# A change to a kernel

A Trainium2 kernel in raw Bass. Each change is traced through the code before it is run; then its result is given, and at the end why.

## The inputs

From the reference program:

~~~python
kernel_name = 'mk_xattn_seq_d1_seqx_r4_f74cc1'
~~~

The reference program's inputs, by name, type and shape:

~~~text
x: float32 [128, 128, 256]
ctx_1024: float32 [128, 128, 256]
mask_BxSxS2_fk0: float32 [128, 128, 128]
L0_xattn_Wq: float32 [256, 256]
L0_xattn_bq: float32 [256]
L0_xattn_Wk: float32 [256, 256]
L0_xattn_bk: float32 [256]
L0_xattn_Wv: float32 [256, 256]
L0_xattn_bv: float32 [256]
L0_xattn_Wo: float32 [256, 256]
L0_xattn_bo: float32 [256]
L0_xattn_Wg: float32 [256, 256]
L0_xattn_bg: float32 [256]
L0_xattn_W1: float32 [1024, 256]
L0_xattn_b1: float32 [1024]
L0_xattn_W2: float32 [256, 1024]
L0_xattn_b2: float32 [256]
L0_xattn_g1: float32 [256]
L0_xattn_be1: float32 [256]
L0_xattn_g2: float32 [256]
L0_xattn_be2: float32 [256]
~~~

## The kernel

This version passes the check below. Parts that the changes do not touch are left out, as marked.

~~~python
from contextlib import ExitStack
import concourse.bass as bass
from concourse import mybir
ALU = mybir.AluOpType
ACT = mybir.ActivationFunctionType
F32 = mybir.dt.float32
F32R = mybir.dt.float32r
I32 = mybir.dt.int32
P = 128
EPS = 1e-5
MASKED = 1e9
LOWEST = -3.0e38
RSQRT_SEED = float(0x5F3759DF)
NEWTON_STEPS = 3
TICKS = 13
TURN_LAG = 3
UP_TICKS = (0, 1, 2, 7)
HIDDEN_TICKS = (1, 2, 3, 8)
DOWN_TICKS = (9, 10, 11, 12)
VALUE_LAG = 5
def later(g):
    return not (isinstance(g, int) and g == 0)
def head_of(c, h):
    return 8 * (h // 2) + 2 * c + h % 2
def xattn_block(nc, x, memory, mask, wqT, wkT, wvT, woT, wgT, w1T, w2T,
                bq, bk, bv, bo, bg, b1, b2, g1, be1, g2, be2, identity, parity, out):
    B, S, D = x.shape
    FF = w1T.shape[1]
    H = 16
    HD = D // H
    GB = 2
    GROUPS = B // GB
    ROWS = GB * S
    KT = D // P
    FT = FF // P
    CH = 4
    CPB = H // CH
    CHUNKS = GB * CPB
    HJ = FT // 2
    SLOT = 32
# ... lines 41 to 45 left out
    with ExitStack() as ctx:
        def sb(name, shape, dt=F32):
            return ctx.enter_context(nc.sbuf_tensor(name, shape, dt))
        def bank(name):
            return ctx.enter_context(nc.psum_tensor(name, [P, 512], F32))
        def sem(name):
            return ctx.enter_context(nc.semaphore(name))
        ident = sb("ident", [P, P])
        par = sb("par", [P, 2])
        g1c, be1c = sb("g1c", [P, KT]), sb("be1c", [P, KT])
        g2c, be2c = sb("g2c", [P, KT]), sb("be2c", [P, KT])
        be1w = sb("be1w", [P, KT, P])
        bqc, bkc, b1c = sb("bqc", [P, KT]), sb("bkc", [P, KT]), sb("b1c", [P, FT])
        bvw, bow, bgw, b2w = (sb(n, [P, D]) for n in ("bvw", "bow", "bgw", "b2w"))
        stage = sb("stage", [P, FT * D])
        weights = {}
        for n, cols in (("q", KT * D), ("k", KT * D), ("v", KT * D), ("o", KT * D), ("g", KT * D),
                        ("1", KT * FF), ("2", FT * D)):
            weights[n] = (sb(f"w{n}_hi", [P, cols], F32R), sb(f"w{n}_lo", [P, cols], F32R))
        def tiles(n, k):
            return [w[:, :].rearrange("p (k n) -> p k n", k=k) for w in weights[n]]
# ... lines 67 to 76 left out
        q_stack = sb("q_stack", [P, CPB, KT, ROWS], F32R)
        k_stack = sb("k_stack", [P, CPB, KT * GB, 2, S], F32R)
        v_aug = sb("v_aug", [P, GB, H, SLOT])
        mask_in, mask_bias = sb("mask_in", [P, GB, S]), sb("mask_bias", [P, GB, S])
        scores = sb("scores", [P, CHUNKS, CH, S])
        row_max = sb("row_max", [P, CHUNKS, CH])
        carrier = sb("carrier", [P, CHUNKS])
        probs = sb("probs", [P, CPB, CH * S])
# ... lines 85 to 96 left out
        c1_5 = sb("c1_5", [P, GB])
# ... lines 98 to 103 left out
        score_ps = [bank("score_ps0"), bank("score_ps1")]
        turn_ps = [bank("turn_ps0"), bank("turn_ps1")]
        value_ps = bank("value_ps")
        ffn_ps = bank("ffn_ps")
        work = [bank("work_ps0"), bank("work_ps1")]
        by_tile = [w[:, :].rearrange("p (k r) -> p k r", k=KT) for w in work]
        by_seq = [w[:, :].rearrange("p (b n) -> p b n", b=GB) for w in work]
        const_loaded, stage_loaded = sem("const_loaded"), sem("stage_loaded")
        folded, split_hi, split_lo = sem("folded"), sem("split_hi"), sem("split_lo")
        shift_ready, shift_added = sem("shift_ready"), sem("shift_added")
        ones_set, be1w_set = sem("ones_set"), sem("be1w_set")
        x_loaded, mem_loaded, mask_loaded = sem("x_loaded"), sem("mem_loaded"), sem("mask_loaded")
# ... lines 116 to 121 left out
        zeros_set = sem("zeros_set")
# ... lines 123 to 137 left out
        def stages_before(i):
            if isinstance(i, int):
                return min(max(i + 1, 0), GROUPS), min(max(i - 1, 0), GROUPS)
            return i + 1, i - 1
        def run(eng, iteration, ahead=2):
            def peeled(i):
                iteration(i, *(0 <= g < GROUPS for g in (i + 2, i + 1, i, i - 1, i - 2)))
            for i in range(-2, 3):
                peeled(i)
            with eng.Fori(3, GROUPS - ahead) as i:
                iteration(i, True, True, True, True, True)
            for i in range(GROUPS - ahead, GROUPS + 2):
                peeled(i)
        SETUP = (("q", wqT, KT), ("k", wkT, KT), ("v", wvT, KT), ("o", woT, KT), ("g", wgT, KT),
                 ("1", w1T, KT), ("2", w2T, FT))
        STACK_DMAS = 6
        SHIFTED = "qkv1"
        CONSTS = 13
        block = ctx.enter_context(nc.Block())
        @block.sync
        def _(sp):
            sp.dma_start(stage[:, 0:KT * D].rearrange("p (k n) -> p k n", k=KT),
                         wqT.rearrange("(k p) n -> p k n", p=P)).then_inc(stage_loaded, 16)
            sp.dma_start(x_in[:], x_rows[0]).then_inc(x_loaded, 16)
            sp.dma_start(ident[:], identity).then_inc(const_loaded, 16)
            sp.dma_start(par[:], parity).then_inc(const_loaded, 16)
            for dst, src in ((g1c, g1), (be1c, be1), (g2c, g2), (be2c, be2), (bqc, bq), (bkc, bk),
                             (b1c, b1)):
                sp.dma_start(dst[:], src).then_inc(const_loaded, 16)
            for dst, src in ((bvw, bv), (bow, bo), (bgw, bg), (b2w, b2)):
                sp.dma_start(dst[:], src.rearrange("(a d) -> a d", a=1).broadcast_to([P, D])
                             ).then_inc(const_loaded, 16)
            sp.dma_start(mask_in[:], mask_rows[0]).then_inc(mask_loaded, 16)
            sp.dma_start(mem_in[:], mem_cols[0]).then_inc(mem_loaded, 16)
            sp.dma_start(x_res[:], x_rows[0]).then_inc(xres_loaded, 16)
            for n, (name, src, k) in enumerate(SETUP):
                if n == 0:
                    continue
                sp.wait_ge(split_lo, n)
                cols = k * src.shape[1]
                sp.dma_start(stage[:, 0:cols].rearrange("p (k n) -> p k n", k=k),
                             src.rearrange("(k p) n -> p k n", p=P)).then_inc(stage_loaded, 16)
            def known(i, low, high):
                return not isinstance(i, int) or low <= i < high
            def iteration(i, norm, front, attn_, out_, ffn):
                if front:
                    sp.wait_ge(q_split, i + 2)
                    sp.wait_ge(k_split, i + 2)
                    for r in range(CPB):
                        if later(i + 1):
                            sp.wait_ge(scores_ready, CHUNKS * i + CPB + r + 1)
                        part = slice(32 * r, 32 * r + 32)
                        for j, (qs, ks) in enumerate(((1, 0), (0, 1), (0, 0))):
                            term = slice(32 * j, 32 * j + 32)
                            sp.dma_start(q_stack[term, r].bitcast(F32), q[qs][part].bitcast(F32)).then_inc(stacked[r], 16)
                            sp.dma_start(k_stack[term, r].bitcast(F32), kk[ks][part].bitcast(F32)).then_inc(stacked[r], 16)
                if known(i, 1, GROUPS):
                    sp.wait_ge(resid_ready, i)
                    sp.dma_start(x_res[:], x_rows[i]).then_inc(xres_loaded, 16)
                if known(i, -1, GROUPS - 2):
                    sp.wait_ge(bias_ready, i + 2)
                    sp.dma_start(mask_in[:], mask_rows[i + 2]).then_inc(mask_loaded, 16)
                if known(i, 0, GROUPS - 1):
                    sp.wait_ge(mem_split, i + 1)
                    sp.dma_start(mem_in[:], mem_cols[i + 1]).then_inc(mem_loaded, 16)
                if known(i, -2, GROUPS - 3):
                    sp.wait_ge(ln1_ready, i + 3)
                    sp.dma_start(x_in[:], x_rows[i + 3]).then_inc(x_loaded, 16)
                if ffn:
                    sp.wait_ge(y_summed, i - 1)
                    sp.dma_start(out_rows[i - 2], y[:]).then_inc(y_stored, 16)
            run(sp, iteration, ahead=3)
            sp.wait_ge(y_stored, 16 * GROUPS)
        @block.scalar
        def _(act):
            act.wait_ge(const_loaded, 16 * CONSTS)
            for k in range(KT):
                last = act.activation(be1w[:, k, :], ident[:], ACT.Identity, bias=be1c[:, k:k + 1],
                                      scale=0.0)
            last.then_inc(be1w_set, 1)
            def split_high(src, dst, ready, count, free, freed, done):
                act.wait_ge(ready, count)
                if freed is not None:
                    act.wait_ge(free, freed)
                act.activation(dst[:], src, ACT.Copy).then_inc(done, 1)
            def iteration(i, norm, front, attn_, out_, ffn):
                for t in range(TICKS):
                    if ffn and t in UP_TICKS:
                        g, n = i - 2, UP_TICKS.index(t)
                        act.wait_ge(hid_ready, HJ * g + n + 1)
                        if n >= 2 or later(g):
                            act.wait_ge(hid_split, HJ * g + n - 1)
                        for j in range(2):
                            last = act.activation(hid[:, n % 2, j, :], ffn_ps[:, j * ROWS:(j + 1) * ROWS],
                                                  ACT.Relu, bias=b1c[:, 2 * n + j:2 * n + j + 1])
                        last.then_inc(hid_relu, 1)
                    if out_ and t == 1:
                        g = i - 1
                        split_high(by_tile[0], attnT[0], attnT_ready, g + 1, proj_ready,
                                   g if later(g) else None, attnT_hi)
                    if front and t == 1:
                        g = i + 1
                        split_high(by_tile[1], xT[0], x_turned, g + 1, v_ready,
                                   g if later(g) else None, x_hi)
                    if attn_ and t in (9, 12):
                        b = 0 if t == 9 else 1
                        act.wait_ge(attended, CHUNKS * i + CPB * (b + 1))
                        if later(i):
                            act.wait_ge(attn_turned, GB * i + b - 1)
                        act.activation(attn_aug[:, b, :], value_ps[:, :], ACT.Copy).then_inc(attn_copied, 1)
                    if attn_ and 0 <= t - TURN_LAG < CHUNKS:
                        k = t - TURN_LAG
                        act.wait_ge(scores_turned, CHUNKS * i + k + 1)
                        if k >= CPB or later(i):
                            act.wait_ge(attended, CHUNKS * i + k - CPB + 1)
                        act.activation(probs[:, k % CPB, :], turn_ps[k % 2][:, :], ACT.Exp
                                       ).then_inc(probs_ready, 1)
                    if out_ and t == 11:
                        g = i - 1
                        split_high(by_tile[1], zT[0], z_turned, g + 1, hid_ready,
                                   HJ * g if later(g) else None, z_hi)
                    if front and t == 3:
                        g = i + 1
                        act.wait_ge(q_ready, g + 1)
                        if later(g):
                            act.wait_ge(scores_ready, CHUNKS * i + CPB)
                        for k in range(KT):
                            last = act.activation(q[0][:, k, :], by_tile[1][:, k, :], ACT.Identity,
                                                  bias=bqc[:, k:k + 1])
                        last.then_inc(q_high, 1)
                    if front and t == 4:
                        g = i + 1
                        act.wait_ge(k_ready, g + 1)
                        if later(g):
                            act.wait_ge(k_split, g)
                        for k in range(KT):
                            last = act.activation(
                                k_full[:, GB * k:GB * (k + 1), :].rearrange("p b s -> p (b s)"),
                                by_tile[0][:, k, :], ACT.Identity, bias=bkc[:, k:k + 1])
                        last.then_inc(k_copied, 1)
            act.wait_ge(shift_added, 4)
            run(act, iteration)
        @block.vector
        def _(dve):
            dve.memset(c1_5[:], 1.5)
            dve.memset(q_stack[96:P].rearrange("p r k n -> p (r k n)").bitcast(F32), 0.0)
            dve.memset(k_stack[96:P].rearrange("p r k e s -> p (r k e s)").bitcast(F32), 0.0
                       ).then_inc(zeros_set, 1)
            dve.memset(v_aug[:], 1.0).then_inc(ones_set, 1)
            dve.wait_ge(const_loaded, 16 * CONSTS)
            gains = {"q": g1c, "k": g1c, "v": g1c, "1": g2c}
            n_fold = n_shift = 0
            for n, (name, src, k) in enumerate(SETUP):
                cols = src.shape[1]
                view = stage[:, 0:k * cols].rearrange("p (k n) -> p k n", k=k)
                dve.wait_ge(stage_loaded, 16 * (n + 1))
                if name in SHIFTED:
                    n_shift += 1
                    dve.wait_ge(shift_ready, n_shift)
                    if name == "q":
                        dve.scalar_tensor_tensor(out=bqc[:], in0=work[0][:, 0:KT], scalar=1.0, in1=bqc[:],
                                                 op0=ALU.mult, op1=ALU.add).then_inc(folded, 1)
                        n_fold += 1
                        dve.wait_ge(folded, n_fold)
                        dve.tensor_scalar(bqc[:], bqc[:], HD ** -0.5, None, ALU.mult).then_inc(shift_added, 1)
                    else:
                        dst, cnt = {"k": (bkc, KT), "v": (bvw, D), "1": (b1c, FT)}[name]
                        dve.tensor_tensor(dst[:], work[0][:, 0:cnt], dst[:], ALU.add).then_inc(shift_added, 1)
                    for j in range(k):
                        last = dve.tensor_scalar(view[:, j, :], view[:, j, :], gains[name][:, j:j + 1],
                                                 HD ** -0.5 if name == "q" else 1.0, ALU.mult, ALU.mult)
                    last.then_inc(folded, 1)
                    n_fold += 1
                    dve.wait_ge(folded, n_fold)
                hi, lo = weights[name]
                flat = stage[:, 0:k * cols]
                dve.tensor_copy(hi[:], flat).then_inc(split_hi, 1)
                dve.wait_ge(split_hi, n + 1)
                dve.tensor_tensor(lo[:], flat, hi[:], ALU.subtract).then_inc(split_lo, 1)
            dve.tensor_tensor(bow[:], bow[:], bgw[:], ALU.add).then_inc(shift_added, 1)
            def layer_norm_stats(g, src, stats, mv, var, nhalf, half, rstd, sems):
                stats_done, mean_done, var_done, half_done, seed_done = sems
                for b in range(GB):
                    last = dve.bn_stats(stats[:, b, :], src[:, b, :])
                last.then_inc(stats_done, 1)
                dve.wait_ge(ones_set, 1)
                dve.wait_ge(stats_done, g + 1)
                for b in range(GB):
                    last = dve.bn_aggr(mv[:, b, :], stats[:, b, :])
                last.then_inc(mean_done, 1)
                dve.wait_ge(mean_done, g + 1)
                dve.tensor_scalar(var[:], mv[:, :, 1], EPS, None, ALU.add).then_inc(var_done, 1)
                dve.tensor_scalar(nhalf[:], mv[:, :, 1], EPS, -0.5, ALU.add, ALU.mult)
                dve.wait_ge(var_done, g + 1)
                dve.tensor_scalar(half[:], var[:].bitcast(I32), 1, None, ALU.logical_shift_right
                                  ).then_inc(half_done, 1)
                dve.wait_ge(half_done, g + 1)
                dve.tensor_scalar(rstd[:].bitcast(I32), half[:], -1.0, RSQRT_SEED, ALU.mult, ALU.add
                                  ).then_inc(seed_done, 1)
            def layer_norm_apply(g, src, mv, rstd, rstd_done, dst, free, done):
                dve.wait_ge(rstd_done, g + 1)
                if later(g):
                    dve.wait_ge(free, g)
                for b in range(GB):
                    last = dve.tensor_scalar(dst[:, b, :], src[:, b, :], mv[:, b, 0:1],
                                             rstd[:, b:b + 1], ALU.subtract, ALU.mult)
                last.then_inc(done, 1)
            def split_low(src, halves, high, count, done):
                dve.wait_ge(high, count)
                dve.tensor_tensor(halves[1][:], src, halves[0][:], ALU.subtract).then_inc(done, 1)
            def iteration(i, norm, front, attn_, out_, ffn):
                for t in range(TICKS):
# ... lines 350 to 363 left out
                    if out_ and t in (0, 1):
# ... lines 365 to 371 left out
                        dve.tensor_tensor(attn[:, b, :].rearrange("p (h e) -> p h e", h=H),
                                          heads[:, :, 0:HD],
                                          den_inv[:, b, :].unsqueeze(2).broadcast_to([P, H, HD]),
                                          ALU.mult).then_inc(attn_normed, 1)
                    if ffn and t in HIDDEN_TICKS:
                        g, n = i - 2, HIDDEN_TICKS.index(t)
# ... lines 378 to 382 left out
                        split_low(by_tile[0], attnT, attnT_hi, i, attnT_split)
                    if front and t == 2:
                        split_low(by_tile[1], xT, x_hi, i + 2, x_split)
                    if front and t == 4:
                        g = i + 1
                        dve.wait_ge(q_high, g + 1)
                        for k in range(KT):
# ... lines 390 to 443 left out
                            dve.wait_ge(proj_ready, i)
                        dve.tensor_copy(memT[0][:], mem_in[:]).then_inc(mem_hi, 1)
                        split_low(mem_in[:], memT, mem_hi, i + 1, mem_split)
                    if norm and t == 11:
                        layer_norm_apply(i + 2, x_in, mv1, rstd1, ln1_rstd, xhat, x_turned, ln1_ready)
                    if ffn and t == 12:
                        g = i - 2
# ... lines 451 to 453 left out
                            dve.wait_ge(y_stored, 16 * g)
                        dve.tensor_tensor(y[:], ffn_ps[:, :].rearrange("p (b n) -> p b n", b=GB),
                                          resid_b2[:], ALU.add).then_inc(y_summed, 1)
            dve.wait_ge(shift_added, 5)
            dve.wait_ge(ones_set, 1)
            run(dve, iteration)
        @block.gpsimd
        def _(pool):
            pool.wait_ge(shift_added, 5)
            def inverse_root(g, newton, var_half, rstd, seed_done, step_done, done):
                pool.wait_ge(seed_done, g + 1)
                steps = (4 * NEWTON_STEPS - 1) * g
                for n in range(NEWTON_STEPS):
                    if n:
                        pool.wait_ge(step_done, steps + 4 * n)
                    pool.tensor_tensor(newton[:], rstd[:], rstd[:], ALU.mult).then_inc(step_done, 1)
                    pool.wait_ge(step_done, steps + 4 * n + 1)
                    pool.tensor_tensor(newton[:], newton[:], var_half[:], ALU.mult).then_inc(step_done, 1)
                    pool.wait_ge(step_done, steps + 4 * n + 2)
                    pool.tensor_tensor(newton[:], newton[:], c1_5[:], ALU.add).then_inc(step_done, 1)
                    pool.wait_ge(step_done, steps + 4 * n + 3)
                    last = pool.tensor_tensor(rstd[:], rstd[:], newton[:], ALU.mult)
                    last.then_inc(step_done if n < NEWTON_STEPS - 1 else done, 1)
            def iteration(i, norm, front, attn_, out_, ffn):
                for t in range(TICKS):
                    if attn_ and t < CHUNKS:
                        pool.wait_ge(scores_masked, CHUNKS * i + t + 1)
                        pool.tensor_tensor(scores[:, t], scores[:, t],
                                           row_max[:, t, :].unsqueeze(2).broadcast_to([P, CH, S]),
                                           ALU.subtract).then_inc(scores_shifted, 1)
                    if ffn and t in HIDDEN_TICKS:
                        g, n = i - 2, HIDDEN_TICKS.index(t)
                        pool.wait_ge(hid_hi, HJ * g + n + 1)
                        pool.tensor_tensor(hT[1][:, 2 * n:2 * n + 2, :], hid[:, n % 2],
                                           hT[0][:, 2 * n:2 * n + 2, :], ALU.subtract
                                           ).then_inc(hid_split, 1)
                    if norm and t == 9:
                        inverse_root(i + 2, newton1, nhalf1, rstd1, ln1_seed, ln1_step, ln1_rstd)
                    if out_ and t == 8:
                        inverse_root(i - 1, newton2, nhalf2, rstd2, ln2_seed, ln2_step, ln2_rstd)
                    if out_ and t == 4:
                        pool.wait_ge(xres_loaded, 16 * i)
                        pool.tensor_tensor(x_res[:], x_res[:],
                                           bow[:, :].unsqueeze(1).broadcast_to([P, GB, D]),
                                           ALU.add).then_inc(xres_biased, 1)
                    if ffn and t == 0:
                        g = i - 2
                        pool.wait_ge(resid_ready, g + 1)
                        if later(g):
                            pool.wait_ge(y_summed, g)
                        pool.tensor_tensor(resid_b2[:], resid[:],
                                           b2w[:, :].unsqueeze(1).broadcast_to([P, GB, D]),
                                           ALU.add).then_inc(resid_biased, 1)
            run(pool, iteration)
        @block.tensor
        def _(pe):
            pe.wait_ge(const_loaded, 16 * CONSTS)
            pe.wait_ge(be1w_set, 1)
            n_shift = 0
            for n, (name, src, k) in enumerate(SETUP):
                if name not in SHIFTED:
                    continue
                cols = src.shape[1]
                view = stage[:, 0:k * cols].rearrange("p (k n) -> p k n", k=k)
                pe.wait_ge(stage_loaded, 16 * (n + 1))
                if n_shift:
                    pe.wait_ge(shift_added, n_shift)
                shift = be2c if name == "1" else be1c
                if name == "v":
                    for j in range(k):
                        last = pe.matmul(work[0][:, 0:D], be1w[:, j, :], view[:, j, :], start=(j == 0),
                                         stop=(j == k - 1))
                else:
                    for m in range(cols // P):
                        for j in range(k):
                            last = pe.matmul(work[0][:, m:m + 1], view[:, j, m * P:(m + 1) * P],
                                             shift[:, j:j + 1], start=(j == 0), stop=(j == k - 1))
                last.then_inc(shift_ready, 1)
                n_shift += 1
            def product(dst, pairs, start=True, stop=True, **more):
                n = len(pairs)
                for j, (lhs, rhs) in enumerate(pairs):
                    pe.matmul(dst, lhs[1], rhs[0], start=start and j == 0, stop=False, **more)
                    pe.matmul(dst, lhs[0], rhs[1], start=False, stop=False, **more)
                    last = pe.matmul(dst, lhs[0], rhs[0], start=False, stop=stop and j == n - 1, **more)
                return last
            def cut(pair, *at):
                return pair[0][at], pair[1][at]
            ALL = slice(None)
            def seq(b):
                return slice(b * S, (b + 1) * S)
            def turn(dst, src):
                for k in range(KT):
                    for b in range(GB):
                        last = pe.transpose(dst[:, k, seq(b)], src[:, b, k * P:(k + 1) * P], ident[:])
                return last
            def up(i, t):
                g, n = i - 2, UP_TICKS.index(t)
                if n == 0:
                    pe.wait_ge(z_split, g + 1)
                    if later(g):
                        pe.wait_ge(y_summed, g)
                else:
                    pe.wait_ge(hid_relu, HJ * g + n)
                for j in range(2):
                    f = 2 * n + j
                    last = product(ffn_ps[:, j * ROWS:(j + 1) * ROWS],
                                   [(cut(w1, ALL, k, slice(f * P, (f + 1) * P)), cut(zT, ALL, k))
                                    for k in range(KT)])
                last.then_inc(hid_ready, 1)
            def heads_turned(i, b):
                pe.wait_ge(attn_copied, GB * (i - 1) + b + 1)
                for c in range(CPB):
                    last = pe.transpose(work[b][:, c * S:(c + 1) * S],
                                        attn_aug[:, b, c * S:(c + 1) * S], ident[:])
                last.then_inc(attn_turned, 1)
            def iteration(i, norm, front, attn_, out_, ffn):
                fronts, outs = stages_before(i)
                for t in range(TICKS):
# ... lines 573 to 627 left out
                    if front and t in (3, 4):
# ... lines 629 to 632 left out
                            pe.wait_ge(attnT_split, i)
                        elif fronts > 0:
                            pe.wait_ge(values_set, GB * fronts)
                        for m in range(KT):
                            last = product(by_tile[1 - which][:, m, :],
                                           [(cut((wq, wk)[which], ALL, k, slice(m * P, (m + 1) * P)),
                                             cut(xT, ALL, k)) for k in range(KT)])
                        last.then_inc((q_ready, k_ready)[which], 1)
                    if out_ and t in (5, 6):
                        b = t - 5
                        if b == 0:
                            pe.wait_ge(attnT_split, i)
                            pe.wait_ge(mem_split, i)
                            if front:
# ... lines 647 to 650 left out
                        if b == GB - 1:
                            last.then_inc(proj_ready, 1)
                    if front and t == 8:
                        pe.wait_ge(k_copied, i + 2)
                        for b in range(GB):
                            last = product(by_seq[0][:, b, :],
                                           [(cut(xT, ALL, k, seq(b)), cut(wv, ALL, k)) for k in range(KT)])
# ... lines 658 to 672 left out
                                               skip_group_check=True)
                        if part == HJ - 1:
                            last.then_inc(down_ready, 1)
            pe.wait_ge(zeros_set, 1)
            pe.wait_ge(split_lo, len(SETUP))
            run(pe, iteration)
def kernel(**inputs):
    import numpy as np
    import concourse.bacc as bacc
    from concourse.bass_utils import run_bass_kernel_spmd
    nc = bacc.Bacc("TRN2", target_bir_lowering=False, num_devices=1)
    arrays, args = {}, []
    def give(name, a):
        arrays[name] = np.ascontiguousarray(a)
        args.append(nc.dram_tensor(name, arrays[name].shape, mybir.dt.from_np(arrays[name].dtype),
                                   kind="ExternalInput").ap())
    give("x_dram", inputs["x"])
    give("memory_dram", np.asarray(inputs["ctx_1024"]).reshape(-1, inputs["ctx_1024"].shape[-1]).T)
    give("mask_dram", inputs["mask_BxSxS2_fk0"])
    order = [16 * head_of(c, h) + e for c in range(4) for h in range(4) for e in range(16)]
    for n in ("Wq", "Wk", "Wv", "Wo", "Wg", "W1", "W2"):
        wT = np.asarray(inputs[f"L0_xattn_{n}"]).T
        give(f"{n}T_dram", wT[order] if n == "Wo" else wT)
    for n in ("bq", "bk", "bv", "bo", "bg", "b1", "b2", "g1", "be1", "g2", "be2"):
        a = np.asarray(inputs[f"L0_xattn_{n}"])
        give(f"{n}_dram", a if n in ("bv", "bo", "bg", "b2") else a.reshape(-1, P).T)
    give("identity_dram", np.eye(P, dtype=np.float32))
    even = (np.arange(P) // 16) % 2 == 0
    give("parity_dram", np.stack([even, ~even], axis=1).astype(np.float32))
    shape = tuple(inputs["x"].shape)
    args.append(nc.dram_tensor("out_dram", shape, F32, kind="ExternalOutput").ap())
    xattn_block(nc, *args)
    r = run_bass_kernel_spmd(nc, [arrays], core_ids=[0])
    return r.results[0]["out_dram"]
~~~

## The check

Each version is built for the chip and then run in the instruction-level simulator with its race detector on. The run must end, and the outputs must be finite and agree with the reference within bounds. A version can fail by a data race, a semaphore race, a deadlock, NaN or inf, wrong values, a read of memory that it has not written, or a refusal by the build. The simulator fills memory that was never written with NaN and refuses most reads of bytes that still belong to an earlier tile.

## Change 1, to the kernel above

~~~diff
--- before.py
+++ after.py
@@ -18,12 +18,15 @@
 HIDDEN_TICKS = (1, 2, 3, 8)
 DOWN_TICKS = (9, 10, 11, 12)
 VALUE_LAG = 5
+VECTORS = (("g1", 2), ("be1", 2), ("g2", 2), ("be2", 2), ("bq", 2), ("bk", 2), ("b1", 8), ("even_odd", 2))
 def later(g):
     return not (isinstance(g, int) and g == 0)
+def is_at(i, n):
+    return isinstance(i, int) and i == n
 def head_of(c, h):
     return 8 * (h // 2) + 2 * c + h % 2
 def xattn_block(nc, x, memory, mask, wqT, wkT, wvT, woT, wgT, w1T, w2T,
-                bq, bk, bv, bo, bg, b1, b2, g1, be1, g2, be2, identity, parity, out):
+                vectors, rows, identity, out):
     B, S, D = x.shape
     FF = w1T.shape[1]
     H = 16
@@ -51,13 +54,15 @@
         def sem(name):
             return ctx.enter_context(nc.semaphore(name))
         ident = sb("ident", [P, P])
-        par = sb("par", [P, 2])
-        g1c, be1c = sb("g1c", [P, KT]), sb("be1c", [P, KT])
-        g2c, be2c = sb("g2c", [P, KT]), sb("be2c", [P, KT])
+        vector_cols, at = {}, 0
+        vec = sb("vec", [P, sum(n for _, n in VECTORS)])
+        for name, n in VECTORS:
+            vector_cols[name] = vec[:, at:at + n]
+            at += n
+        g1c, be1c, g2c, be2c, bqc, bkc, b1c, par = (vector_cols[name] for name, _ in VECTORS)
+        row = sb("row", [P, 4, D])
+        bvw, bow, bgw, b2w = (row[:, n, :] for n in range(4))
         be1w = sb("be1w", [P, KT, P])
-        bqc, bkc, b1c = sb("bqc", [P, KT]), sb("bkc", [P, KT]), sb("b1c", [P, FT])
-        bvw, bow, bgw, b2w = (sb(n, [P, D]) for n in ("bvw", "bow", "bgw", "b2w"))
-        stage = sb("stage", [P, FT * D])
         weights = {}
         for n, cols in (("q", KT * D), ("k", KT * D), ("v", KT * D), ("o", KT * D), ("g", KT * D),
                         ("1", KT * FF), ("2", FT * D)):
@@ -108,8 +113,11 @@
         work = [bank("work_ps0"), bank("work_ps1")]
         by_tile = [w[:, :].rearrange("p (k r) -> p k r", k=KT) for w in work]
         by_seq = [w[:, :].rearrange("p (b n) -> p b n", b=GB) for w in work]
-        const_loaded, stage_loaded = sem("const_loaded"), sem("stage_loaded")
-        folded, split_hi, split_lo = sem("folded"), sem("split_hi"), sem("split_lo")
+        vec_loaded, row_loaded, ident_loaded = sem("vec_loaded"), sem("row_loaded"), sem("ident_loaded")
+        weight_loaded = {n: sem(f"w{n}_loaded") for n in "qkvog12"}
+        folded, up_folded = sem("folded"), sem("up_folded")
+        split_hi, weights_hi, split_lo = sem("split_hi"), sem("weights_hi"), sem("split_lo")
+        rows_summed, c1_5_set = sem("rows_summed"), sem("c1_5_set")
         shift_ready, shift_added = sem("shift_ready"), sem("shift_added")
         ones_set, be1w_set = sem("ones_set"), sem("be1w_set")
         x_loaded, mem_loaded, mask_loaded = sem("x_loaded"), sem("mem_loaded"), sem("mask_loaded")
@@ -139,44 +147,56 @@
             if isinstance(i, int):
                 return min(max(i + 1, 0), GROUPS), min(max(i - 1, 0), GROUPS)
             return i + 1, i - 1
-        def run(eng, iteration, ahead=2):
+        def run(eng, iteration, ahead=2, after_first=None, after_second=None):
             def peeled(i):
                 iteration(i, *(0 <= g < GROUPS for g in (i + 2, i + 1, i, i - 1, i - 2)))
             for i in range(-2, 3):
                 peeled(i)
+                if i == -2 and after_first is not None:
+                    after_first()
+                if i == -1 and after_second is not None:
+                    after_second()
             with eng.Fori(3, GROUPS - ahead) as i:
                 iteration(i, True, True, True, True, True)
             for i in range(GROUPS - ahead, GROUPS + 2):
                 peeled(i)
-        SETUP = (("q", wqT, KT), ("k", wkT, KT), ("v", wvT, KT), ("o", woT, KT), ("g", wgT, KT),
-                 ("1", w1T, KT), ("2", w2T, FT))
+        SETUP = {"q": (wqT, KT), "k": (wkT, KT), "v": (wvT, KT), "o": (woT, KT), "g": (wgT, KT),
+                 "1": (w1T, KT), "2": (w2T, FT)}
+        SPLIT_AT = {n: j + 1 for j, n in enumerate(SETUP)}
+        SHIFTED = "qkv1"
+        SHIFTS_AT = {"q": ffn_ps[:, 0:KT], "k": score_ps[0][:, 0:KT], "v": score_ps[1][:, 0:D],
+                     "1": value_ps[:, 0:FT]}
         STACK_DMAS = 6
-        SHIFTED = "qkv1"
-        CONSTS = 13
+        def raw(name):
+            if name == "2":
+                return probs[:].rearrange("p c n -> p (c n)")
+            if name == "g":
+                return y[:].rearrange("p b n -> p (b n)")
+            at, n = {"q": (0, 1), "k": (1, 1), "v": (2, 1), "o": (3, 1), "1": (4, 4)}[name]
+            return scores[:, at:at + n].rearrange("p t h s -> p (t h s)")
         block = ctx.enter_context(nc.Block())
         @block.sync
         def _(sp):
-            sp.dma_start(stage[:, 0:KT * D].rearrange("p (k n) -> p k n", k=KT),
-                         wqT.rearrange("(k p) n -> p k n", p=P)).then_inc(stage_loaded, 16)
+            def load_weight(name):
+                src, k = SETUP[name]
+                sp.dma_start(raw(name).rearrange("p (k n) -> p k n", k=k),
+                             src.rearrange("(k p) n -> p k n", p=P)).then_inc(weight_loaded[name], 16)
             sp.dma_start(x_in[:], x_rows[0]).then_inc(x_loaded, 16)
-            sp.dma_start(ident[:], identity).then_inc(const_loaded, 16)
-            sp.dma_start(par[:], parity).then_inc(const_loaded, 16)
-            for dst, src in ((g1c, g1), (be1c, be1), (g2c, g2), (be2c, be2), (bqc, bq), (bkc, bk),
-                             (b1c, b1)):
-                sp.dma_start(dst[:], src).then_inc(const_loaded, 16)
-            for dst, src in ((bvw, bv), (bow, bo), (bgw, bg), (b2w, b2)):
-                sp.dma_start(dst[:], src.rearrange("(a d) -> a d", a=1).broadcast_to([P, D])
-                             ).then_inc(const_loaded, 16)
+            sp.dma_start(vec[:], vectors).then_inc(vec_loaded, 16)
+            load_weight("q")
+            sp.dma_start(ident[:], identity).then_inc(ident_loaded, 16)
+            load_weight("k")
+            load_weight("v")
+            sp.dma_start(row[:].rearrange("p n d -> p (n d)"),
+                         rows.rearrange("(a d) -> a d", a=1).broadcast_to([P, 4 * D])
+                         ).then_inc(row_loaded, 16)
             sp.dma_start(mask_in[:], mask_rows[0]).then_inc(mask_loaded, 16)
+            load_weight("o")
+            load_weight("g")
             sp.dma_start(mem_in[:], mem_cols[0]).then_inc(mem_loaded, 16)
             sp.dma_start(x_res[:], x_rows[0]).then_inc(xres_loaded, 16)
-            for n, (name, src, k) in enumerate(SETUP):
-                if n == 0:
-                    continue
-                sp.wait_ge(split_lo, n)
-                cols = k * src.shape[1]
-                sp.dma_start(stage[:, 0:cols].rearrange("p (k n) -> p k n", k=k),
-                             src.rearrange("(k p) n -> p k n", p=P)).then_inc(stage_loaded, 16)
+            load_weight("1")
+            load_weight("2")
             def known(i, low, high):
                 return not isinstance(i, int) or low <= i < high
             def iteration(i, norm, front, attn_, out_, ffn):
@@ -210,7 +230,8 @@
             sp.wait_ge(y_stored, 16 * GROUPS)
         @block.scalar
         def _(act):
-            act.wait_ge(const_loaded, 16 * CONSTS)
+            act.wait_ge(vec_loaded, 16)
+            act.wait_ge(ident_loaded, 16)
             for k in range(KT):
                 last = act.activation(be1w[:, k, :], ident[:], ACT.Identity, bias=be1c[:, k:k + 1],
                                       scale=0.0)
@@ -222,6 +243,8 @@
                 act.activation(dst[:], src, ACT.Copy).then_inc(done, 1)
             def iteration(i, norm, front, attn_, out_, ffn):
                 for t in range(TICKS):
+                    if is_at(i, 2) and t == 0:
+                        act.wait_ge(shift_added, 4)
                     if ffn and t in UP_TICKS:
                         g, n = i - 2, UP_TICKS.index(t)
                         act.wait_ge(hid_ready, HJ * g + n + 1)
@@ -258,6 +281,8 @@
                                    HJ * g if later(g) else None, z_hi)
                     if front and t == 3:
                         g = i + 1
+                        if not later(g):
+                            act.wait_ge(shift_added, 2)
                         act.wait_ge(q_ready, g + 1)
                         if later(g):
                             act.wait_ge(scores_ready, CHUNKS * i + CPB)
@@ -275,46 +300,60 @@
                                 k_full[:, GB * k:GB * (k + 1), :].rearrange("p b s -> p (b s)"),
                                 by_tile[0][:, k, :], ACT.Identity, bias=bkc[:, k:k + 1])
                         last.then_inc(k_copied, 1)
-            act.wait_ge(shift_added, 4)
-            run(act, iteration)
+            def high_parts():
+                for n, name in enumerate("og12"):
+                    act.wait_ge(weight_loaded[name], 16)
+                    if name == "1":
+                        act.wait_ge(shift_ready, len(SHIFTED))
+                        w = raw("1").rearrange("p (k n) -> p k n", k=KT)
+                        for k in range(KT):
+                            last = act.activation(w[:, k, :], w[:, k, :], ACT.Copy, scale=g2c[:, k:k + 1])
+                        last.then_inc(up_folded, 1)
+                        act.wait_ge(up_folded, 1)
+                    act.activation(weights[name][0][:], raw(name), ACT.Copy).then_inc(weights_hi, 1)
+            run(act, iteration, after_second=high_parts)
         @block.vector
         def _(dve):
-            dve.memset(c1_5[:], 1.5)
-            dve.memset(q_stack[96:P].rearrange("p r k n -> p (r k n)").bitcast(F32), 0.0)
-            dve.memset(k_stack[96:P].rearrange("p r k e s -> p (r k e s)").bitcast(F32), 0.0
-                       ).then_inc(zeros_set, 1)
             dve.memset(v_aug[:], 1.0).then_inc(ones_set, 1)
-            dve.wait_ge(const_loaded, 16 * CONSTS)
-            gains = {"q": g1c, "k": g1c, "v": g1c, "1": g2c}
-            n_fold = n_shift = 0
-            for n, (name, src, k) in enumerate(SETUP):
-                cols = src.shape[1]
-                view = stage[:, 0:k * cols].rearrange("p (k n) -> p k n", k=k)
-                dve.wait_ge(stage_loaded, 16 * (n + 1))
-                if name in SHIFTED:
-                    n_shift += 1
-                    dve.wait_ge(shift_ready, n_shift)
-                    if name == "q":
-                        dve.scalar_tensor_tensor(out=bqc[:], in0=work[0][:, 0:KT], scalar=1.0, in1=bqc[:],
-                                                 op0=ALU.mult, op1=ALU.add).then_inc(folded, 1)
-                        n_fold += 1
-                        dve.wait_ge(folded, n_fold)
-                        dve.tensor_scalar(bqc[:], bqc[:], HD ** -0.5, None, ALU.mult).then_inc(shift_added, 1)
-                    else:
-                        dst, cnt = {"k": (bkc, KT), "v": (bvw, D), "1": (b1c, FT)}[name]
-                        dve.tensor_tensor(dst[:], work[0][:, 0:cnt], dst[:], ALU.add).then_inc(shift_added, 1)
-                    for j in range(k):
-                        last = dve.tensor_scalar(view[:, j, :], view[:, j, :], gains[name][:, j:j + 1],
-                                                 HD ** -0.5 if name == "q" else 1.0, ALU.mult, ALU.mult)
-                    last.then_inc(folded, 1)
-                    n_fold += 1
-                    dve.wait_ge(folded, n_fold)
-                hi, lo = weights[name]
-                flat = stage[:, 0:k * cols]
-                dve.tensor_copy(hi[:], flat).then_inc(split_hi, 1)
+            dve.wait_ge(vec_loaded, 16)
+            dve.wait_ge(ones_set, 1)
+            def add_shift(name):
+                dst = {"q": bqc, "k": bkc, "v": bvw, "1": b1c}[name]
+                dve.wait_ge(shift_ready, SHIFTED.index(name) + 1)
+                if name == "v":
+                    dve.wait_ge(row_loaded, 16)
+                add = dve.tensor_tensor(dst, SHIFTS_AT[name], dst, ALU.add)
+                if name != "q":
+                    add.then_inc(shift_added, 1)
+                    return
+                add.then_inc(folded, 1)
+                dve.wait_ge(folded, 1)
+                dve.tensor_scalar(bqc, bqc, HD ** -0.5, None, ALU.mult).then_inc(shift_added, 1)
+            def low_part(name):
+                dve.tensor_tensor(weights[name][1][:], raw(name), weights[name][0][:], ALU.subtract
+                                  ).then_inc(split_lo, 1)
+            def fold_and_split(name):
+                dve.wait_ge(weight_loaded[name], 16)
+                add_shift(name)
+                view = raw(name).rearrange("p (k n) -> p k n", k=KT)
+                for j in range(KT):
+                    last = dve.tensor_scalar(view[:, j, :], view[:, j, :], g1c[:, j:j + 1],
+                                             HD ** -0.5 if name == "q" else 1.0, ALU.mult, ALU.mult)
+                last.then_inc(folded, 1)
+                n = SHIFTED.index(name)
+                dve.wait_ge(folded, n + 2)
+                dve.tensor_copy(weights[name][0][:], raw(name)).then_inc(split_hi, 1)
                 dve.wait_ge(split_hi, n + 1)
-                dve.tensor_tensor(lo[:], flat, hi[:], ALU.subtract).then_inc(split_lo, 1)
-            dve.tensor_tensor(bow[:], bow[:], bgw[:], ALU.add).then_inc(shift_added, 1)
+                low_part(name)
+            def keys_and_values():
+                fold_and_split("k")
+                fold_and_split("v")
+            def low_parts():
+                dve.tensor_tensor(bow, bow, bgw, ALU.add).then_inc(rows_summed, 1)
+                add_shift("1")
+                for n, name in enumerate("og12"):
+                    dve.wait_ge(weights_hi, n + 1)
+                    low_part(name)
             def layer_norm_stats(g, src, stats, mv, var, nhalf, half, rstd, sems):
                 stats_done, mean_done, var_done, half_done, seed_done = sems
                 for b in range(GB):
@@ -383,6 +422,8 @@
                         split_low(by_tile[0], attnT, attnT_hi, i, attnT_split)
                     if front and t == 2:
                         split_low(by_tile[1], xT, x_hi, i + 2, x_split)
+                    if is_at(i, -1) and t == 4:
+                        dve.wait_ge(shift_added, 3)
                     if front and t == 4:
                         g = i + 1
                         dve.wait_ge(q_high, g + 1)
@@ -444,6 +485,8 @@
                             dve.wait_ge(proj_ready, i)
                         dve.tensor_copy(memT[0][:], mem_in[:]).then_inc(mem_hi, 1)
                         split_low(mem_in[:], memT, mem_hi, i + 1, mem_split)
+                    if is_at(i, -2) and t == 10:
+                        fold_and_split("q")
                     if norm and t == 11:
                         layer_norm_apply(i + 2, x_in, mv1, rstd1, ln1_rstd, xhat, x_turned, ln1_ready)
                     if ffn and t == 12:
@@ -454,12 +497,17 @@
                             dve.wait_ge(y_stored, 16 * g)
                         dve.tensor_tensor(y[:], ffn_ps[:, :].rearrange("p (b n) -> p b n", b=GB),
                                           resid_b2[:], ALU.add).then_inc(y_summed, 1)
-            dve.wait_ge(shift_added, 5)
-            dve.wait_ge(ones_set, 1)
-            run(dve, iteration)
+            run(dve, iteration, after_first=keys_and_values, after_second=low_parts)
         @block.gpsimd
         def _(pool):
-            pool.wait_ge(shift_added, 5)
+            pool.memset(c1_5[:], 1.5).then_inc(c1_5_set, 1)
+            pool.wait_ge(c1_5_set, 1)
+            pool.memset(q_stack[96:P].rearrange("p r k n -> p (r k n)").bitcast(F32), 0.0
+                        ).then_inc(zeros_set, 1)
+            pool.wait_ge(zeros_set, 1)
+            pool.memset(k_stack[96:P].rearrange("p r k e s -> p (r k e s)").bitcast(F32), 0.0
+                        ).then_inc(zeros_set, 1)
+            pool.wait_ge(zeros_set, 2)
             def inverse_root(g, newton, var_half, rstd, seed_done, step_done, done):
                 pool.wait_ge(seed_done, g + 1)
                 steps = (4 * NEWTON_STEPS - 1) * g
@@ -492,6 +540,8 @@
                     if out_ and t == 8:
                         inverse_root(i - 1, newton2, nhalf2, rstd2, ln2_seed, ln2_step, ln2_rstd)
                     if out_ and t == 4:
+                        if is_at(i, 1):
+                            pool.wait_ge(rows_summed, 1)
                         pool.wait_ge(xres_loaded, 16 * i)
                         pool.tensor_tensor(x_res[:], x_res[:],
                                            bow[:, :].unsqueeze(1).broadcast_to([P, GB, D]),
@@ -507,29 +557,23 @@
             run(pool, iteration)
         @block.tensor
         def _(pe):
-            pe.wait_ge(const_loaded, 16 * CONSTS)
-            pe.wait_ge(be1w_set, 1)
-            n_shift = 0
-            for n, (name, src, k) in enumerate(SETUP):
-                if name not in SHIFTED:
-                    continue
-                cols = src.shape[1]
-                view = stage[:, 0:k * cols].rearrange("p (k n) -> p k n", k=k)
-                pe.wait_ge(stage_loaded, 16 * (n + 1))
-                if n_shift:
-                    pe.wait_ge(shift_added, n_shift)
-                shift = be2c if name == "1" else be1c
+            def shift_product(name):
+                k = KT
+                src, shift = SETUP[name][0], (be2c if name == "1" else be1c)
+                view = raw(name).rearrange("p (k n) -> p k n", k=k)
+                dst = SHIFTS_AT[name]
+                pe.wait_ge(weight_loaded[name], 16)
                 if name == "v":
+                    pe.wait_ge(be1w_set, 1)
                     for j in range(k):
-                        last = pe.matmul(work[0][:, 0:D], be1w[:, j, :], view[:, j, :], start=(j == 0),
-                                         stop=(j == k - 1))
+                        last = pe.matmul(dst, be1w[:, j, :], view[:, j, :],
+                                         start=(j == 0), stop=(j == k - 1))
                 else:
-                    for m in range(cols // P):
+                    for m in range(src.shape[1] // P):
                         for j in range(k):
-                            last = pe.matmul(work[0][:, m:m + 1], view[:, j, m * P:(m + 1) * P],
+                            last = pe.matmul(dst[:, m:m + 1], view[:, j, m * P:(m + 1) * P],
                                              shift[:, j:j + 1], start=(j == 0), stop=(j == k - 1))
                 last.then_inc(shift_ready, 1)
-                n_shift += 1
             def product(dst, pairs, start=True, stop=True, **more):
                 n = len(pairs)
                 for j, (lhs, rhs) in enumerate(pairs):
@@ -549,6 +593,8 @@
                 return last
             def up(i, t):
                 g, n = i - 2, UP_TICKS.index(t)
+                if is_at(i, 2) and n == 0:
+                    pe.wait_ge(split_lo, SPLIT_AT["2"])
                 if n == 0:
                     pe.wait_ge(z_split, g + 1)
                     if later(g):
@@ -633,6 +679,8 @@
                             pe.wait_ge(attnT_split, i)
                         elif fronts > 0:
                             pe.wait_ge(values_set, GB * fronts)
+                        if is_at(i, -1):
+                            pe.wait_ge(split_lo, SPLIT_AT["qk"[which]])
                         for m in range(KT):
                             last = product(by_tile[1 - which][:, m, :],
                                            [(cut((wq, wk)[which], ALL, k, slice(m * P, (m + 1) * P)),
@@ -640,6 +688,8 @@
                         last.then_inc((q_ready, k_ready)[which], 1)
                     if out_ and t in (5, 6):
                         b = t - 5
+                        if is_at(i, 1) and b == 0:
+                            pe.wait_ge(split_lo, SPLIT_AT["g"])
                         if b == 0:
                             pe.wait_ge(attnT_split, i)
                             pe.wait_ge(mem_split, i)
@@ -651,6 +701,8 @@
                         if b == GB - 1:
                             last.then_inc(proj_ready, 1)
                     if front and t == 8:
+                        if is_at(i, -1):
+                            pe.wait_ge(split_lo, SPLIT_AT["v"])
                         pe.wait_ge(k_copied, i + 2)
                         for b in range(GB):
                             last = product(by_seq[0][:, b, :],
@@ -673,9 +725,12 @@
                                                skip_group_check=True)
                         if part == HJ - 1:
                             last.then_inc(down_ready, 1)
-            pe.wait_ge(zeros_set, 1)
-            pe.wait_ge(split_lo, len(SETUP))
-            run(pe, iteration)
+            pe.wait_ge(vec_loaded, 16)
+            for name in "qkv":
+                shift_product(name)
+            pe.wait_ge(ident_loaded, 16)
+            pe.wait_ge(zeros_set, 2)
+            run(pe, iteration, after_second=lambda: shift_product("1"))
 def kernel(**inputs):
     import numpy as np
     import concourse.bacc as bacc
@@ -693,12 +748,13 @@
     for n in ("Wq", "Wk", "Wv", "Wo", "Wg", "W1", "W2"):
         wT = np.asarray(inputs[f"L0_xattn_{n}"]).T
         give(f"{n}T_dram", wT[order] if n == "Wo" else wT)
-    for n in ("bq", "bk", "bv", "bo", "bg", "b1", "b2", "g1", "be1", "g2", "be2"):
-        a = np.asarray(inputs[f"L0_xattn_{n}"])
-        give(f"{n}_dram", a if n in ("bv", "bo", "bg", "b2") else a.reshape(-1, P).T)
+    rows = np.arange(P) // 16 % 2
+    vectors = {"even_odd": np.stack([rows == 0, rows == 1], axis=1).astype(np.float32)}
+    for n, cols in VECTORS[:-1]:
+        vectors[n] = np.asarray(inputs[f"L0_xattn_{n}"]).reshape(cols, P).T
+    give("vectors_dram", np.concatenate([vectors[n] for n, _ in VECTORS], axis=1))
+    give("rows_dram", np.concatenate([np.asarray(inputs[f"L0_xattn_{n}"]) for n in ("bv", "bo", "bg", "b2")]))
     give("identity_dram", np.eye(P, dtype=np.float32))
-    even = (np.arange(P) // 16) % 2 == 0
-    give("parity_dram", np.stack([even, ~even], axis=1).astype(np.float32))
     shape = tuple(inputs["x"].shape)
     args.append(nc.dram_tensor("out_dram", shape, F32, kind="ExternalOutput").ap())
     xattn_block(nc, *args)
~~~

### Trace

1. The hunks, in order.
 - Module and signature: `VECTORS` (2·6+8+2 = 22 columns), `is_at`, and the arguments `vectors, rows, identity, out`.
 - SBUF: `vec` and `row` replace many tiles; `stage` is gone.
 - Semaphores: per-weight `weight_loaded`, `vec_loaded`, `row_loaded`, `ident_loaded`, `up_folded`, `weights_hi`, `rows_summed`, `c1_5_set`.
 - `run`: hooks after i=-2 and i=-1.
 - `SETUP`, `SPLIT_AT`, `SHIFTS_AT` (`ffn_ps`, two `score_ps`, `value_ps`), and `raw` over `scores`, `probs`, `y`.
 - SP: all loads up front, with no wait between weights.
 - ACT: new waits, and `high_parts` for o, g, 1, 2.
 - DVE: `fold_and_split` for q, k, v, `low_parts`, and waits on `shift_added`.
 - Pool: the `c1_5`, `q_stack` and `k_stack` memsets move here, plus a `rows_summed` wait.
 - PE: `shift_product`, and `split_lo` waits at first uses.
 - Host: packed arrays.

2. Shapes. `by_tile` cuts 512 columns into KT parts of ROWS = 2S, and `b1` has 8 columns, so FT=8, KT=2, D=256, FF=1024, S=128, CHUNKS=8. `scores[:, t]` holds 4·128 = 512 floats. q, k, v and o need 2·256 = 512 each, slots 0 to 3. "1" needs 2·1024 = 2048, slots 4 to 7. `probs` is 4·512 = 2048 = 8·256 for "2". `y` takes g's 512 by its use as `p b n` with GB=2; its declaration is left out. No two weights overlap. SBUF shrinks by about 8 KiB of `stage`.

3. Host order. `VECTORS` runs g1, be1, g2, be2, bq, bk, b1, even_odd, and the unpacking names `g1c, be1c, g2c, be2c, bqc, bkc, b1c, par` in that order. `rows` is bv, bo, bg, b2, and `row[:, n, :]` is unpacked to bvw, bow, bgw, b2w. `args` gets x, memory, mask, seven weights, vectors, rows, identity, out, which fits the signature.

4. Does PE read a weight before it lands, or after it is overwritten? `shift_product` waits `weight_loaded[name], 16`, with one DMA per semaphore, so 16 means all landed. Its shift columns come from `vec`, behind `pe.wait_ge(vec_loaded, 16)`; v adds `be1w_set`. It increments `shift_ready` 1, 2, 3 for q, k, v and 4 for "1". DVE's `add_shift` waits `SHIFTED.index(name) + 1`, the same numbers, before the in-place fold. ACT folds "1" after `shift_ready` 4. Every overwrite follows PE's read.

5. DVE counters. `folded`: bqc's add makes 1 (waited), q's fold 2 with wait n+2=2, k's 3 with wait 3, v's 4 with wait 4. `split_hi` is 1, 2, 3 with waits n+1. `split_lo` becomes q 1, k 2, v 3, then o, g, 1, 2 give 4 to 7, agreeing with `SPLIT_AT`. Each same-engine read after write has a semaphore, which the Trainium skill's Vector page requires because the drain alone does not protect it.

6. PSUM. The q shift sits in `ffn_ps`, k in `score_ps[0]`, v in `score_ps[1]`, each read by DVE after its `shift_ready`. Each start flag clears the bank's bits while completed columns keep their data, so columns m=0 and m=1 are safe. Could a main-loop matmul hit a bank before DVE has read it? `score_ps` matmuls for group 0 need the stacked operands; SP issues those after `q_split` and `k_split`, produced by DVE in i=-1, after `keys_and_values`. `ffn_ps` is first used by `up` at i=2, behind `split_lo` 7. `value_ps` is read in `low_parts`, before DVE's i=0; the values need `probs`, made from turned scores that are masked in i=0. The PE waits for the score and value products lie in lines left out; the handshakes printed on the other engines give this chain.

7. Aliased `scores`. Group 0's scores are first processed when `attn_` holds, i=0. DVE's `low_parts` comes before that in its queue, and `weights_hi` 1 to 4 show ACT's reads are done. DVE knows q, k, v landed from its own waits, and o, g, 1, 2 through ACT's waits. The pool's subtraction follows `scores_masked`. The write itself is in a left-out span.

8. Aliased `probs` and `y`. ACT's first Exp waits `scores_turned` 1, which follows pool's shift, which follows masking, which follows `low_part("2")` on DVE. So the overwrite follows both readers. `y` is written by DVE at i=2, t=12, behind `down_ready`, whose matmuls follow PE's wait for `split_lo` 7 and so `low_part("g")`; ACT's read is covered by `weights_hi` 2.

9. Removed waits, one by one. ACT began with `shift_added` 4. Now `bqc` and `bkc` at i=-1 come after `shift_added` 2, and `b1c` at i=2 after 4. DVE's 5 becomes its own wait for 3 before the values. `bow` plus `bgw` is added on DVE after `row_loaded` was waited for v; pool waits `rows_summed` at i=1, t=4, which also covers `b2w` at i=2. PE's `ident` has `ident_loaded`; the stacks have `zeros_set` 2. DVE's `par` has `vec_loaded`. w_o and w_g at i=1 have `split_lo` 5, w_1 and w_2 at i=2 have 7.

10. Pool. `c1_5_set` 1, `zeros_set` 1 and 2 are each waited, so the Newton step reads a finished `c1_5`. The memsets touch SBUF partitions 96 to 127 only, while stack DMAs write 0 to 95. No PSUM is involved.

11. Deadlock? PE's first products need loads, vec, and `be1w_set` from ACT, which needs vec and ident: all unconditional DMAs. DVE at i=-2, t=10 waits `shift_ready` 1, already independent of DVE. `ln1_ready` 1 then comes at t=11, and `shift_added` 2 from the first hook. ACT at i=-1 needs q and k products, which need `split_lo` 1 and 2, made earlier. After i=-1, PE issues "1" into `value_ps`; its i=-1 waits concern DVE and ACT work of i=-1, not hooks. ACT's `high_parts` then sees 4, and DVE's `low_parts` sees 4 and `weights_hi` 1 to 4. No edge goes backwards. The peeled integers -2 to 2 all reach `is_at`; the loop index is not an int, so `is_at` is never true for it.

12. Semaphore meaning. `shift_added` is incremented by DVE only, `weights_hi` by ACT only, `shift_ready` by PE only, all in queue order. Each weight has its own DMA semaphore, so no mixed increments meet a wait.

13. Operands. `add_shift` has one PSUM input and one SBUF input. ACT's `Copy` with `scale=g2c[:, k:k + 1]` is a [128,1] fp32 pointer; the ScalarE page allows scale as a per-partition operand, and none is used for bias. Writing `weights[name][0]` as F32R through Copy mirrors the form already used for activations. In-place folding names the same elements. The scale on q is still applied once to bias and weights.

14. Weighing. The riskiest new access is raw weights in `scores` and `probs`; `weights_hi` covers ACT's reads against DVE's writes, and ACT's `scores_turned` wait covers `probs`. The remaining doubt is in left-out iteration lines, perhaps an early use of `value_ps`, `scores` or `y`. No fault follows from the printed lines; a pass is expected.

Verdict before the run: it passes the check (chance of passing: 82 in 100).

### Result

The version passed the check.

## Why change 1 passed

A near version failed with a data race:

~~~text
RaceCondition: Serialization hazard (Pool instruction with Q7 core 6 writing SBUF partitions 96-111 then Pool instruction with Q7 core 0 writing SBUF partitions 96-111): the earlier instruction is Pool instruction #5 and engine Pool is only synchronized with Pool instructions through #4 when the current instruction issues; two Q7 cores both reading, or both writing, the same 16 SBUF partitions at the same time can corrupt data and hang the Pool engine (seen on trn2 hardware). Make the Pool engine wait for the earlier instruction's completion before it issues the current one.
Earlier instruction:
[cut]
~~~

From that version to this one (the hunks that bear on the fault; 3 others are left out):

~~~diff
--- before.py
+++ after.py
@@ -502,8 +502,11 @@
         def _(pool):
             pool.memset(c1_5[:], 1.5).then_inc(c1_5_set, 1)
-            pool.memset(q_stack[96:P].rearrange("p r k n -> p (r k n)").bitcast(F32), 0.0)
+            pool.wait_ge(c1_5_set, 1)
+            pool.memset(q_stack[96:P].rearrange("p r k n -> p (r k n)").bitcast(F32), 0.0
+                        ).then_inc(zeros_set, 1)
+            pool.wait_ge(zeros_set, 1)
             pool.memset(k_stack[96:P].rearrange("p r k e s -> p (r k e s)").bitcast(F32), 0.0
                         ).then_inc(zeros_set, 1)
-            pool.wait_ge(c1_5_set, 1)
+            pool.wait_ge(zeros_set, 2)
             def inverse_root(g, newton, var_half, rstd, seed_done, step_done, done):
                 pool.wait_ge(seed_done, g + 1)
@@ -727,5 +730,5 @@
                 shift_product(name)
             pe.wait_ge(ident_loaded, 16)
-            pe.wait_ge(zeros_set, 1)
+            pe.wait_ge(zeros_set, 2)
             run(pe, iteration, after_second=lambda: shift_product("1"))
 def kernel(**inputs):
~~~

The riskiest place is the Pool prologue. `pool.memset(c1_5[:], 1.5)` starts at partition 0, so Q7 core 6 writes partitions 96-111. The next memset, on `q_stack[96:P]`, starts at partition 96, and cores count from the start partition, so core 0 writes the same partitions. `pool.wait_ge(c1_5_set, 1)` between them keeps the passing version right.

In the near version that wait stood after both stack memsets, so nothing separated the first two. The message names core 6 then core 0, both writing partitions 96-111, with Pool synchronized only through #4 when #5 is the earlier instruction. The pair is likely `c1_5` then `q_stack`: the message's details are cut, but the cores and their order fit.

`pool.wait_ge(zeros_set, 2)` guards the opposite change of cores, from the `k_stack` memset at start 96 to later Pool work at start 0. The two stack memsets share a start, so the map gives no core change between them; whether the wait between them is needed was not run. PE's count rises to 2 because each stack memset now increments `zeros_set`.

The deciding rule comes from the message: Pool must wait for the earlier instruction's completion. The skill page agrees that consecutive Pool instructions are no barrier between cores, though its stated case is a stale read.

On a chip. No chip run of this version is shown, and a pass in the simulator leaves that open.

The trace in hindsight. Step 10 lists the deciding waits, but for another reason: a finished `c1_5` for the Newton step. It never counts cores by start partition. Its words "The memsets touch SBUF partitions 96 to 127 only" are false: the `c1_5` memset covers all 128 partitions, which is what makes the overlap; only the two stack memsets keep to 96-127. Step 11 is wrong to say that PE's i=-1 waits concern "not hooks": at i=-1 PE waits `split_lo` 2 and 3, which DVE makes in the first hook, `keys_and_values`; that hook comes before DVE's i=-1, so no deadlock follows. `folded` 1 to 4, `split_lo` 1 to 7 and 22 columns recount. Step 14 places the main risk in aliased weights, not in Pool. Steps 6 to 8 lean on left-out iteration lines, as steps 6, 7 and 14 partly admit; for `value_ps`, `scores` and `y` the pass settles those doubts in the simulator.

To carry over. When memsets move to Pool with different start partitions, map the Q7 cores from each operand's start and check that Pool waits for completion wherever two cores would touch the same 16 partitions.
